# A change to a kernel

A Trainium2 kernel in Tile. Each change is traced through the code before it is run; then its result is given, and at the end why.

## The inputs

From the reference program:

~~~python
kernel_name = 'mk_adj_preln_d2_adj_512_f85b59'
def setup_inputs(seed: int = 0):
    np.random.seed(seed)
    _w = jnp.asarray
    def _rec_inputs():
        import jax
        import jax.numpy as jnp
        _gk = jax.random.key(seed)
        x = -0.0003929 + 0.9999 * jax.random.normal(jax.random.fold_in(_gk, 1), (128, 128, 512), jnp.float32)
        _w = (1.0 + jnp.arange(128, dtype=jnp.float32)) ** -0.5
        _w = _w / _w.mean()
        _pij = jnp.clip(0.0625 * _w[:, None] * _w[None, :], 0.0, 1.0)
        _a = jax.random.uniform(jax.random.fold_in(_gk, 2), (128, 128)) < _pij
        _a = jnp.logical_or(_a, jnp.swapaxes(_a, -1, -2))
        _a = jnp.logical_or(_a, jnp.eye(128, dtype=bool))
        _af = _a.astype(jnp.float32)
        _af = _af * jax.random.uniform(jax.random.fold_in(_gk, 3), (128, 128), jnp.float32, 0.05, 1)
        adj = _af
        return x, adj
    x, adj = _rec_inputs()
    def _L0_gnn_setup():
        import jax, jax.numpy as jnp
        import numpy as np
        B, N, F_IN, F_OUT = (16, 2048, 512, 512)
        key = jax.random.key(seed)
        k1, k2, k3 = jax.random.split(key, 3)
        x = jax.random.normal(k1, (B, N, F_IN), dtype=jnp.float32)
        adj = jax.random.uniform(k2, (N, N), dtype=jnp.float32)
        bound = np.sqrt(6.0 / F_OUT)
        weight = jax.random.uniform(k3, (F_IN, F_OUT), dtype=jnp.float32, minval=-bound, maxval=bound)
        bias = jnp.zeros((F_OUT,), dtype=jnp.float32)
        return {'x': x, 'adj': adj, 'weight': weight, 'bias': bias}
    _L0_gnn_all = _L0_gnn_setup()
    _L0_gnn_in = {k: v for k, v in _L0_gnn_all.items() if k in ('weight', 'bias', )}
    del _L0_gnn_all
    def _L1_gnn_setup():
        import jax, jax.numpy as jnp
        import numpy as np
        B, N, D, H = (4, 2048, 512, 8)
        HD = D // H
        key = jax.random.key(seed)
        ks = jax.random.split(key, 10)
        x = jax.random.normal(ks[0], (B, N, D), dtype=jnp.float32)
        adj = (jax.random.uniform(ks[1], (N, N)) < 0.1).astype(jnp.float32)
        s = 1.0 / np.sqrt(D)
        Wq = jax.random.normal(ks[2], (D, D), dtype=jnp.float32) * s
        Wk = jax.random.normal(ks[3], (D, D), dtype=jnp.float32) * s
        Wv = jax.random.normal(ks[4], (D, D), dtype=jnp.float32) * s
        Wo = jax.random.normal(ks[5], (D, D), dtype=jnp.float32) * s
        bq = jnp.zeros((D,), jnp.float32)
        bk = jnp.zeros((D,), jnp.float32)
        bv = jnp.zeros((D,), jnp.float32)
        bo = jnp.zeros((D,), jnp.float32)
        return {'x': x, 'adj': adj, 'Wq': Wq, 'bq': bq, 'Wk': Wk, 'bk': bk, 'Wv': Wv, 'bv': bv, 'Wo': Wo, 'bo': bo}
    _L1_gnn_all = _L1_gnn_setup()
    _L1_gnn_in = {k: v for k, v in _L1_gnn_all.items() if k in ('Wq', 'bq', 'Wk', 'bk', 'Wv', 'bv', 'Wo', 'bo', )}
    del _L1_gnn_all
    return {
        "x": x,
        "adj": adj,
        "L0_gnn_weight": _L0_gnn_in["weight"],
        "L0_gnn_bias": _L0_gnn_in["bias"],
        "L1_gnn_Wq": _L1_gnn_in["Wq"],
        "L1_gnn_bq": _L1_gnn_in["bq"],
        "L1_gnn_Wk": _L1_gnn_in["Wk"],
        "L1_gnn_bk": _L1_gnn_in["bk"],
        "L1_gnn_Wv": _L1_gnn_in["Wv"],
        "L1_gnn_bv": _L1_gnn_in["bv"],
        "L1_gnn_Wo": _L1_gnn_in["Wo"],
        "L1_gnn_bo": _L1_gnn_in["bo"],
    }
~~~

## The kernel

This version passes the check below.

~~~python
from contextlib import ExitStack
import concourse.bass as bass
import concourse.tile as tile
from concourse import mybir
from concourse.masks import make_identity
from concourse._compat import with_exitstack
F32 = mybir.dt.float32
AF = mybir.ActivationFunctionType
ALU = mybir.AluOpType
AX = mybir.AxisListType
EPS = 1e-5
NEG = 1e9
A11, A12, S1, A22, S2, S3, S4 = range(7)
W11, W21, W22, T1, T2, T3, T4 = range(7)
PRODUCTS = ((A11, W11), (A12, W21), (S1, T1), (S2, T2), (A22, T4), (S3, T3), (S4, W22))
@with_exitstack
def kernel_body(
    ctx: ExitStack,
    tc: tile.TileContext,
    x: bass.AP,
    adj: bass.AP,
    w0: bass.AP,
    b0: bass.AP,
    wq: bass.AP,
    bq: bass.AP,
    wk: bass.AP,
    bk: bass.AP,
    wv: bass.AP,
    bv: bass.AP,
    wo: bass.AP,
    bo: bass.AP,
    out: bass.AP,
):
    nc = tc.nc
    B, N, D = x.shape
    P = 128
    H = 8
    HD = D // H
    NC = D // P
    GB = 4
    NG = B // GB
    SCALE = HD ** -0.5
    const = ctx.enter_context(tc.tile_pool(name="const", bufs=1))
    xp = ctx.enter_context(tc.tile_pool(name="xp", bufs=8))
    hp = ctx.enter_context(tc.tile_pool(name="hp", bufs=3))
    op = ctx.enter_context(tc.tile_pool(name="op", bufs=1))
    qp = ctx.enter_context(tc.tile_pool(name="qp", bufs=1))
    ap = ctx.enter_context(tc.tile_pool(name="ap", bufs=3))
    tp = ctx.enter_context(tc.tile_pool(name="tp", bufs=2))
    sp = ctx.enter_context(tc.tile_pool(name="sp", bufs=6))
    ps_c = ctx.enter_context(tc.tile_pool(name="ps_c", bufs=4, space=bass.MemoryType.PSUM))
    ps_t = ctx.enter_context(tc.tile_pool(name="ps_t", bufs=2, space=bass.MemoryType.PSUM))
    ps_s = ctx.enter_context(tc.tile_pool(name="ps_s", bufs=1, space=bass.MemoryType.PSUM))
    def small_bank(name):
        return ps_t.tile([P, 512], F32, tag="bank", name=name)
    adj_sb = const.tile([P, N], F32, name="adj_sb")
    nc.sync.dma_start(adj_sb, adj)
    xts = {}
    def load_x(g):
        for half in range(2):
            t = xp.tile([P, 2, D], F32, tag="xt", name=f"xt_{g}_{half}")
            b = g * GB + 2 * half
            nc.sync.dma_start(t, x[b : b + 2].rearrange("b n f -> n b f"))
            xts[g, half] = t
    load_x(0)
    w_sb = {}
    w12 = {}
    def load_w(name, w):
        t = const.tile([P, 7, 2, 256], F32, name=f"w_{name}")
        u = hp.tile([P, 2, 256], F32, tag="h", name=f"w12_{name}")
        q = w.rearrange("(k c p) (o f) -> k o p c f", p=P, c=2, f=256)
        nc.scalar.dma_start(t[:, W11], q[0, 0])
        nc.scalar.dma_start(u, q[0, 1])
        nc.scalar.dma_start(t[:, W22], q[1, 1])
        nc.scalar.dma_start(t[:, W21], q[1, 0])
        w_sb[name], w12[name] = t, u
    def combine_w(name):
        t, u = w_sb[name], w12[name]
        nc.vector.tensor_tensor(t[:, T1], u, t[:, W11], ALU.subtract)
        nc.vector.tensor_tensor(t[:, T2], t[:, W22], t[:, T1], ALU.subtract)
        nc.vector.tensor_tensor(t[:, T3], t[:, W22], u, ALU.subtract)
        nc.vector.tensor_tensor(t[:, T4], t[:, W21], t[:, T2], ALU.subtract)
    def load_b(name, b):
        t = const.tile([P, D], F32, name=f"b_{name}")
        nc.scalar.dma_start(t, b.partition_broadcast(P))
        return t
    load_w("0", w0)
    b0_bc = load_b("0", b0)
    ident = const.tile([P, P], F32, name="ident")
    make_identity(nc, ident)
    mhalf = const.tile([P, 2], F32, name="mhalf")
    nc.vector.memset(mhalf, -0.5)
    deg = const.tile([P, 1], F32, name="deg")
    nc.vector.tensor_reduce(deg, adj_sb, AX.X, ALU.add)
    pos = const.tile([P, 1], F32, name="pos")
    nc.vector.tensor_scalar(pos, deg, 0.0, None, ALU.is_gt)
    degc = const.tile([P, 1], F32, name="degc")
    nc.vector.tensor_scalar(degc, deg, 1.1754944e-38, None, ALU.max)
    dis = const.tile([P, 1], F32, name="dis")
    nc.gpsimd.tensor_tensor(dis, degc, mhalf[:, 0:1], ALU.pow)
    disz = const.tile([P, 1], F32, name="disz")
    nc.vector.tensor_tensor(disz, dis, pos, ALU.mult)
    an = const.tile([P, N], F32, name="an")
    nc.vector.tensor_scalar(an, adj_sb, disz, None, ALU.mult)
    pt_an = small_bank("pt_an")
    nc.tensor.transpose(pt_an[:, :N], an, ident)
    ant = const.tile([P, N], F32, name="ant")
    nc.vector.tensor_scalar(ant, pt_an[:, :N], disz, None, ALU.mult)
    msk = const.tile([P, N], F32, name="msk")
    nc.vector.tensor_scalar(msk, adj_sb, 1.0, NEG, ALU.subtract, ALU.mult)
    combine_w("0")
    def norm_scale_shift(src, name):
        st = sp.tile([P, 2, 6], F32, tag="st", name=f"st_{name}")
        mv = sp.tile([P, 2, 2], F32, tag="mv", name=f"mv_{name}")
        for j in range(2):
            nc.vector.bn_stats(st[:, j, :], src[:, j, :])
            nc.vector.bn_aggr(mv[:, j, :], st[:, j, :])
        ve = sp.tile([P, 2], F32, tag="ve", name=f"ve_{name}")
        nc.vector.tensor_scalar(ve, mv[:, :, 1], EPS, None, ALU.add)
        rs = sp.tile([P, 2], F32, tag="rs", name=f"rs_{name}")
        nc.gpsimd.tensor_tensor(rs, ve, mhalf, ALU.pow)
        nb = sp.tile([P, 2], F32, tag="nb", name=f"nb_{name}")
        nc.vector.scalar_tensor_tensor(nb, mv[:, :, 0], -1.0, rs, ALU.mult, ALU.mult)
        return rs, nb
    def normalised(src, j, scale_shift, name):
        rs, nb = scale_shift
        h = hp.tile([P, D], F32, tag="h", name=name)
        nc.scalar.activation(h, src[:, j, :], AF.Relu, bias=nb[:, j : j + 1], scale=rs[:, j : j + 1])
        return h
    def add_bias(t, bias):
        nc.gpsimd.tensor_tensor(t, t, bias.unsqueeze(1).to_broadcast([P, 2, D]), ALU.add)
    def operands(name):
        return op.tile([P, 7, 2, 2, P], F32, tag=f"op_{name[0]}", name=f"op_{name}")
    def blocks_of(t, b):
        half, j = divmod(b, 2)
        return t[:, 2 * half : 2 * half + 2, :, j, :]
    def combine_a(t):
        nc.vector.tensor_tensor(t[:, S3], t[:, A11], t[:, S1], ALU.subtract)
        nc.vector.tensor_tensor(t[:, S1], t[:, S1], t[:, A22], ALU.add)
        nc.vector.tensor_tensor(t[:, S2], t[:, S1], t[:, A11], ALU.subtract)
        nc.vector.tensor_tensor(t[:, S4], t[:, A12], t[:, S2], ALU.subtract)
    def products(bank, a, w, n, first, weights_stay):
        i, k = PRODUCTS[n]
        for c in range(2):
            for r in range(2):
                if weights_stay:
                    lhsT, rhs = w[:, k, c, r * P : (r + 1) * P], a[:, i, c].rearrange("p j n -> p (j n)")
                else:
                    lhsT, rhs = a[:, i, c, r, :], w[:, k, c, :]
                nc.tensor.matmul(
                    bank[:, r, :],
                    lhsT,
                    rhs,
                    start=first and c == 0 and r == 0,
                    stop=True,
                    skip_group_check=True,
                )
    def projection(name, a, w, first_read, second_read, weights_stay):
        banks = {}
        def step(n):
            def bank(key):
                if key not in banks:
                    banks[key] = ps_c.tile([P, 2, 256], F32, tag="chain", name=f"c{key}_{name}")
                return banks[key]
            key = "abdacad"[n]
            fresh = key not in banks
            t = bank(key)
            products(t, a(), w_sb[w], n, fresh, weights_stay)
            if n == 0:
                first_read((0, 0), t)
            elif n == 1:
                second_read((0, 0), t)
            elif n == 2:
                first_read((1, 1), t)
            elif n == 3:
                first_read((0, 1), t)
            elif n == 4:
                first_read((1, 0), t)
            elif n == 5:
                second_read((1, 0), t)
                second_read((1, 1), t)
            else:
                second_read((0, 1), t)
        return [lambda n=n: step(n) for n in range(7)]
    scale1, op_a, op_h, op_o = {}, {}, {}, {}
    def ln1(g, half):
        scale1[g, half] = norm_scale_shift(xts[g, half], f"1_{g}_{half}")
    def gcn_mix(g, b):
        half, j = divmod(b, 2)
        if b == 0:
            op_a[g] = operands(f"a_{g}")
        h = normalised(xts[g, half], j, scale1[g, half], f"h_{g}_{b}")
        pa = small_bank(f"pa_{g}_{b}")
        for c in range(NC):
            nc.tensor.matmul(pa[:, c * P : (c + 1) * P], h[:, c * P : (c + 1) * P], ant, start=True, stop=True)
        nc.vector.tensor_copy(blocks_of(op_a[g], b), pa.rearrange("p (y c n) -> p y c n", y=2, c=2))
        if j == 1:
            add_bias(xts[g, half], b0_bc)
        if b == GB - 1:
            combine_a(op_a[g])
    def residual_reads(g):
        def read(block, bank):
            half, y = block
            t = xts[g, half][:, :, y * 256 : (y + 1) * 256]
            nc.vector.tensor_tensor(t, bank, t, ALU.add)
        return read
    def gcn_weight(g):
        read = residual_reads(g)
        return projection(f"w_{g}", lambda: op_a[g], "0", read, read, False)
    h2s = {}
    def ln2(g, half):
        t = xts[g, half]
        s = norm_scale_shift(t, f"2_{g}_{half}")
        h2s[g, half] = s
    def transpose_h(g, b):
        half, j = divmod(b, 2)
        if b == 0:
            op_h[g] = operands(f"h_{g}")
        h2 = normalised(xts[g, half], j, h2s[g, half], f"h2_{g}_{b}")
        pt = small_bank(f"pt_{g}_{b}")
        for c in range(NC):
            nc.tensor.transpose(pt[:, c * P : (c + 1) * P], h2[:, c * P : (c + 1) * P], ident)
        nc.scalar.copy(blocks_of(op_h[g], b), pt.rearrange("p (y c n) -> p y c n", y=2, c=2))
        if j == 1:
            add_bias(xts[g, half], bo_bc)
        if b == GB - 1:
            combine_a(op_h[g])
    qs, ks, vs = {}, {}, {}
    def qk(g, i):
        nm, store = (("q", qs), ("k", ks))[i]
        def region(block):
            half, y = block
            return store[g][:, 2 * y : 2 * y + 2, half * 256 : (half + 1) * 256]
        def first_read(block, bank):
            if g not in store:
                store[g] = qp.tile([P, NC, GB * P], F32, tag=nm, name=f"{nm}_{g}")
            dst = region(block)
            for r in range(2):
                oc = 2 * block[1] + r
                nc.scalar.activation(
                    dst[:, r, :], bank[:, r, :], AF.Identity, bias=bqk[:, i, oc : oc + 1], scale=1.0
                )
        def second_read(block, bank):
            dst = region(block)
            nc.vector.tensor_tensor(dst, bank, dst, ALU.add)
        return projection(f"{nm}_{g}", lambda: op_h[g], nm, first_read, second_read, True)
    def values(g):
        def region(block):
            half, y = block
            return vs[g][:, 2 * half : 2 * half + 2, y * 256 : (y + 1) * 256]
        def first_read(block, bank):
            if g not in vs:
                vs[g] = qp.tile([P, GB, D], F32, tag="v", name=f"v_{g}")
            nc.scalar.copy(region(block), bank)
        def second_read(block, bank):
            dst = region(block)
            nc.vector.tensor_tensor(dst, bank, dst, ALU.add)
        return projection(f"v_{g}", lambda: op_h[g], "v", first_read, second_read, False)
    atts, aTs = {}, {}
    def scores(g, b):
        cols = slice(b * P, (b + 1) * P)
        pss = ps_s.tile([P, 2, NC, P], F32, tag="pss", name=f"pss_{g}_{b}")
        for c in range(NC):
            for p in range(2):
                rows = slice(p * HD, (p + 1) * HD)
                nc.tensor.matmul(pss[:, p, c, :], qs[g][rows, c, cols], ks[g][rows, c, cols], start=True, stop=True)
        att = ap.tile([P, H, P], F32, tag="att", name=f"att_{g}_{b}")
        nc.vector.scalar_tensor_tensor(
            att,
            pss.rearrange("q p c k -> q (p c) k"),
            SCALE,
            msk.unsqueeze(1).to_broadcast([P, H, P]),
            ALU.mult,
            ALU.add,
        )
        nmx = sp.tile([P, H], F32, tag="nmx", name=f"nmx_{g}_{b}")
        nc.vector.tensor_reduce(nmx, att, AX.X, ALU.max, negate=True)
        sm = sp.tile([P, H], F32, tag="sm", name=f"sm_{g}_{b}")
        for h in range(H):
            nc.scalar.activation(
                att[:, h, :], att[:, h, :], AF.Exp, bias=nmx[:, h : h + 1], scale=1.0, accum_out=sm[:, h : h + 1]
            )
        rsm = sp.tile([P, H], F32, tag="rsm", name=f"rsm_{g}_{b}")
        nc.vector.reciprocal(rsm, sm)
        nc.gpsimd.tensor_tensor(att, att, rsm.unsqueeze(2).to_broadcast([P, H, P]), ALU.mult)
        atts[g, b] = att
    def transpose_att(g, b):
        att = atts.pop((g, b))
        aT = tp.tile([P, H, P], F32, tag="aT", name=f"aT_{g}_{b}")
        for p in range(2):
            pt = small_bank(f"paT_{g}_{b}_{p}")
            for c in range(NC):
                nc.tensor.transpose(pt[:, c * P : (c + 1) * P], att[:, p * NC + c, :], ident)
            dst = aT[:, p * NC : (p + 1) * NC, :].rearrange("k c q -> k (c q)")
            if p == 0:
                nc.scalar.copy(dst, pt)
            else:
                nc.vector.tensor_copy(dst, pt)
        aTs[g, b] = aT
    def attend(g, b):
        if b == 0:
            op_o[g] = operands(f"o_{g}")
        aT = aTs.pop((g, b))
        po = small_bank(f"po_{g}_{b}")
        for c in range(NC):
            for p in range(2):
                h = 2 * c + p
                nc.tensor.matmul(
                    po[p * HD : (p + 1) * HD, c * P : (c + 1) * P],
                    vs[g][:, b, h * HD : (h + 1) * HD],
                    aT[:, p * NC + c, :],
                    start=True,
                    stop=True,
                )
        nc.scalar.copy(blocks_of(op_o[g], b), po.rearrange("p (y c n) -> p y c n", y=2, c=2))
        if b == GB - 1:
            combine_a(op_o[g])
    def attention_out(g):
        read = residual_reads(g)
        return projection(f"y_{g}", lambda: op_o[g], "o", read, read, False)
    def store(g):
        for half in range(2):
            b = g * GB + 2 * half
            nc.sync.dma_start(out[b : b + 2].rearrange("b n f -> n b f"), xts.pop((g, half)))
    def small(t, place):
        n, a, p = t + 1, t, t - 1
        return {
            "W0": [(attend, p, 0)],
            "W1": [(transpose_h, a, 2)],
            "W2": [(transpose_att, p, 2)],
            "W3": [(transpose_h, a, 3)],
            "W4": [(attend, p, 1)],
            "W6": [(transpose_att, p, 3)],
            "Q0": [(attend, p, 2), (ln2, n, 0)],
            "Q1": [(ln2, n, 1), (ln1, n + 1, 0)],
            "Q2": [(ln1, n + 1, 1)],
            "Q3": [(attend, p, 3)],
            "K0": [(gcn_mix, n + 1, 0)],
            "K2": [(gcn_mix, n + 1, 1)],
            "K4": [(gcn_mix, n + 1, 2)],
            "K6": [(gcn_mix, n + 1, 3)],
            "V1": [(scores, a, 0)],
            "V5": [(scores, a, 1)],
            "Y1": [(transpose_att, a, 0)],
            "Y2": [(scores, a, 2)],
            "Y3": [(transpose_h, n, 0)],
            "Y5": [(transpose_att, a, 1), (transpose_h, n, 1)],
            "Y6": [(scores, a, 3)],
        }.get(place, [])
    def steps(t, place):
        for f, g, *rest in small(t, place):
            if 0 <= g < NG:
                f(g, *rest)
    with tc.manual_schedule(engines={mybir.EngineType.PE}):
        ln1(0, 0)
        ln1(0, 1)
        for b in range(GB):
            gcn_mix(0, b)
        for name, w in (("q", wq), ("k", wk), ("v", wv), ("o", wo)):
            load_w(name, w)
            if name == "q":
                bqk = const.tile([P, 2, NC], F32, name="bqk")
                with nc.allow_non_contiguous_dma(reason="two bias vectors, once"):
                    nc.scalar.dma_start(bqk[:, 0, :], bq.rearrange("(c p) -> p c", p=P))
                    nc.scalar.dma_start(bqk[:, 1, :], bk.rearrange("(c p) -> p c", p=P))
            if name == "o":
                bo_bc = load_b("o", bo)
                bv_c = const.tile([P, NC], F32, name="bv_c")
                with nc.allow_non_contiguous_dma(reason="one bias vector, once"):
                    nc.scalar.dma_start(bv_c, bv.rearrange("(c p) -> p c", p=P))
                bvb = hp.tile([P, NC, P], F32, tag="h", name="bvb")
                nc.vector.tensor_copy(bvb, bv_c.unsqueeze(2).to_broadcast([P, NC, P]))
                pb = small_bank("pb")
                t, u = w_sb["o"], w12["o"]
                for y, rows in enumerate(((t[:, W11], t[:, W21]), (u, t[:, W22]))):
                    for c in range(NC):
                        nc.tensor.matmul(
                            pb[:, y * 256 : (y + 1) * 256],
                            bvb[:, c, :],
                            rows[c // 2][:, c % 2, :],
                            start=(c == 0),
                            stop=(c == NC - 1),
                        )
                nc.vector.tensor_tensor(bo_bc, pb, bo_bc, ALU.add)
            combine_w(name)
        for t in range(-1, NG + 1):
            if 0 <= t + 2 < NG:
                load_x(t + 2)
            for kind, g, seven in (
                ("W", t + 1, gcn_weight),
                ("Q", t, lambda g: qk(g, 0)),
                ("K", t, lambda g: qk(g, 1)),
                ("V", t, values),
                ("Y", t - 1, attention_out),
            ):
                dense = seven(g) if 0 <= g < NG else [None] * 7
                for n in range(7):
                    steps(t, f"{kind}{n}")
                    if dense[n] is not None:
                        dense[n]()
            if 0 <= t - 1 < NG:
                store(t - 1)
_INS = [
    "x",
    "adj",
    "L0_gnn_weight",
    "L0_gnn_bias",
    "L1_gnn_Wq",
    "L1_gnn_bq",
    "L1_gnn_Wk",
    "L1_gnn_bk",
    "L1_gnn_Wv",
    "L1_gnn_bv",
    "L1_gnn_Wo",
    "L1_gnn_bo",
]
_OUTS = [((128, 128, 512), "float32")]
def kernel(**inputs):
    import numpy as _np
    import concourse.bacc as _bacc
    import concourse.tile as _tile
    from concourse import mybir as _mybir
    from concourse.bass_utils import run_bass_kernel_spmd as _run
    nc = _bacc.Bacc("TRN2", target_bir_lowering=False, num_devices=1)
    arrays, args = {}, []
    for name in _INS:
        a = _np.ascontiguousarray(inputs[name])
        arrays[f"in_{name}_dram"] = a
        args.append(nc.dram_tensor(f"in_{name}_dram", a.shape, _mybir.dt.from_np(a.dtype), kind="ExternalInput").ap())
    for i, (shape, dtype) in enumerate(_OUTS):
        dt = _mybir.dt.from_np(_np.dtype(dtype))
        args.append(nc.dram_tensor(f"out_{i}_dram", shape, dt, kind="ExternalOutput").ap())
    with _tile.TileContext(nc) as tc:
        kernel_body(tc, *args)
    r = _run(nc, [arrays], core_ids=[0])
    got = tuple(r.results[0][f"out_{i}_dram"] for i in range(len(_OUTS)))
    return got[0]
~~~

## The check

Each version is built for the chip and then run in the instruction-level simulator with its race detector on. The run must end, and the outputs must be finite and agree with the reference within bounds. A version can fail by a data race, a semaphore race, a deadlock, NaN or inf, wrong values, a read of memory that it has not written, or a refusal by the build. The simulator fills memory that was never written with NaN and refuses most reads of bytes that still belong to an earlier tile. Tile gives a tile its slot at its first write; tiles of one tag take their slots in the order in which the code first writes them, while other ready work may be reordered; a deadlock over slots is found when the kernel is built.

## Change 1, to the kernel above

~~~diff
--- before.py
+++ after.py
@@ -62,53 +62,80 @@
             b = g * GB + 2 * half
             nc.sync.dma_start(t, x[b : b + 2].rearrange("b n f -> n b f"))
             xts[g, half] = t
+    w_sb, w12 = {}, {}
+    def load_w(name, w, spare):
+        t = const.tile([P, 7, 2, 256], F32, name=f"w_{name}")
+        q = w.rearrange("(k c p) (o f) -> k o p c f", p=P, c=2, f=256)
+        nc.sync.dma_start(t[:, W11], q[0, 0])
+        nc.sync.dma_start(t[:, W21], q[1, 0])
+        nc.sync.dma_start(spare, q[0, 1])
+        nc.sync.dma_start(t[:, W22], q[1, 1])
+        w_sb[name], w12[name] = t, spare
+    def load_b(name, b):
+        t = const.tile([P, D], F32, name=f"b_{name}")
+        nc.sync.dma_start(t, b.partition_broadcast(P))
+        return t
+    spare = [ap.tile([P, 2, 2, 256], F32, tag="att", name=f"w12_{i}") for i in range(3)]
     load_x(0)
-    w_sb = {}
-    w12 = {}
-    def load_w(name, w):
-        t = const.tile([P, 7, 2, 256], F32, name=f"w_{name}")
-        u = hp.tile([P, 2, 256], F32, tag="h", name=f"w12_{name}")
-        q = w.rearrange("(k c p) (o f) -> k o p c f", p=P, c=2, f=256)
-        nc.scalar.dma_start(t[:, W11], q[0, 0])
-        nc.scalar.dma_start(u, q[0, 1])
-        nc.scalar.dma_start(t[:, W22], q[1, 1])
-        nc.scalar.dma_start(t[:, W21], q[1, 0])
-        w_sb[name], w12[name] = t, u
+    load_w("0", w0, spare[0][:, 0])
+    b0_bc = load_b("0", b0)
+    load_x(1)
+    load_w("q", wq, spare[1][:, 0])
+    bqk = const.tile([P, 2, NC], F32, name="bqk")
+    with nc.allow_non_contiguous_dma(reason="two bias vectors, once"):
+        nc.sync.dma_start(bqk[:, 0, :], bq.rearrange("(c p) -> p c", p=P))
+        nc.sync.dma_start(bqk[:, 1, :], bk.rearrange("(c p) -> p c", p=P))
+    load_w("k", wk, spare[1][:, 1])
+    load_w("o", wo, spare[2][:, 0])
+    bo_bc = load_b("o", bo)
+    bv_c = const.tile([P, NC], F32, name="bv_c")
+    with nc.allow_non_contiguous_dma(reason="one bias vector, once"):
+        nc.sync.dma_start(bv_c, bv.rearrange("(c p) -> p c", p=P))
+    load_w("v", wv, spare[2][:, 1])
+    ident = const.tile([P, P], F32, name="ident")
+    mhalf = const.tile([P, 2], F32, name="mhalf")
+    ant = const.tile([P, N], F32, name="ant")
+    msk = const.tile([P, N], F32, name="msk")
+    def constants():
+        make_identity(nc, ident)
+        nc.vector.memset(mhalf, -0.5)
+        deg = const.tile([P, 1], F32, name="deg")
+        nc.vector.tensor_reduce(deg, adj_sb, AX.X, ALU.add)
+        degc = const.tile([P, 1], F32, name="degc")
+        nc.vector.tensor_scalar(degc, deg, 1.1754944e-38, None, ALU.max)
+        dis = const.tile([P, 1], F32, name="dis")
+        nc.gpsimd.tensor_tensor(dis, degc, mhalf[:, 0:1], ALU.pow)
+        pos = const.tile([P, 1], F32, name="pos")
+        nc.vector.tensor_scalar(pos, deg, 0.0, None, ALU.is_gt)
+        nc.vector.tensor_scalar(msk, adj_sb, 1.0, NEG, ALU.subtract, ALU.mult)
+        disz = const.tile([P, 1], F32, name="disz")
+        nc.vector.tensor_tensor(disz, dis, pos, ALU.mult)
+        an = const.tile([P, N], F32, name="an")
+        nc.vector.tensor_scalar(an, adj_sb, disz, None, ALU.mult)
+        pt_an = small_bank("pt_an")
+        nc.tensor.transpose(pt_an[:, :N], an, ident)
+        nc.vector.tensor_scalar(ant, pt_an[:, :N], disz, None, ALU.mult)
     def combine_w(name):
         t, u = w_sb[name], w12[name]
         nc.vector.tensor_tensor(t[:, T1], u, t[:, W11], ALU.subtract)
         nc.vector.tensor_tensor(t[:, T2], t[:, W22], t[:, T1], ALU.subtract)
+        nc.vector.tensor_tensor(t[:, T4], t[:, W21], t[:, T2], ALU.subtract)
         nc.vector.tensor_tensor(t[:, T3], t[:, W22], u, ALU.subtract)
-        nc.vector.tensor_tensor(t[:, T4], t[:, W21], t[:, T2], ALU.subtract)
-    def load_b(name, b):
-        t = const.tile([P, D], F32, name=f"b_{name}")
-        nc.scalar.dma_start(t, b.partition_broadcast(P))
-        return t
-    load_w("0", w0)
-    b0_bc = load_b("0", b0)
-    ident = const.tile([P, P], F32, name="ident")
-    make_identity(nc, ident)
-    mhalf = const.tile([P, 2], F32, name="mhalf")
-    nc.vector.memset(mhalf, -0.5)
-    deg = const.tile([P, 1], F32, name="deg")
-    nc.vector.tensor_reduce(deg, adj_sb, AX.X, ALU.add)
-    pos = const.tile([P, 1], F32, name="pos")
-    nc.vector.tensor_scalar(pos, deg, 0.0, None, ALU.is_gt)
-    degc = const.tile([P, 1], F32, name="degc")
-    nc.vector.tensor_scalar(degc, deg, 1.1754944e-38, None, ALU.max)
-    dis = const.tile([P, 1], F32, name="dis")
-    nc.gpsimd.tensor_tensor(dis, degc, mhalf[:, 0:1], ALU.pow)
-    disz = const.tile([P, 1], F32, name="disz")
-    nc.vector.tensor_tensor(disz, dis, pos, ALU.mult)
-    an = const.tile([P, N], F32, name="an")
-    nc.vector.tensor_scalar(an, adj_sb, disz, None, ALU.mult)
-    pt_an = small_bank("pt_an")
-    nc.tensor.transpose(pt_an[:, :N], an, ident)
-    ant = const.tile([P, N], F32, name="ant")
-    nc.vector.tensor_scalar(ant, pt_an[:, :N], disz, None, ALU.mult)
-    msk = const.tile([P, N], F32, name="msk")
-    nc.vector.tensor_scalar(msk, adj_sb, 1.0, NEG, ALU.subtract, ALU.mult)
-    combine_w("0")
+    def output_bias():
+        bvb = hp.tile([P, NC, P], F32, tag="h", name="bvb")
+        nc.vector.tensor_copy(bvb, bv_c.unsqueeze(2).to_broadcast([P, NC, P]))
+        pb = small_bank("pb")
+        t, u = w_sb["o"], w12["o"]
+        for y, rows in enumerate(((t[:, W11], t[:, W21]), (u, t[:, W22]))):
+            for c in range(NC):
+                nc.tensor.matmul(
+                    pb[:, y * 256 : (y + 1) * 256],
+                    bvb[:, c, :],
+                    rows[c // 2][:, c % 2, :],
+                    start=(c == 0),
+                    stop=(c == NC - 1),
+                )
+        nc.vector.tensor_tensor(bo_bc, pb, bo_bc, ALU.add)
     def norm_scale_shift(src, name):
         st = sp.tile([P, 2, 6], F32, tag="st", name=f"st_{name}")
         mv = sp.tile([P, 2, 2], F32, tag="mv", name=f"mv_{name}")
@@ -129,16 +156,16 @@
         return h
     def add_bias(t, bias):
         nc.gpsimd.tensor_tensor(t, t, bias.unsqueeze(1).to_broadcast([P, 2, D]), ALU.add)
-    def operands(name):
-        return op.tile([P, 7, 2, 2, P], F32, tag=f"op_{name[0]}", name=f"op_{name}")
+    def operands(tag, name):
+        return op.tile([P, 7, 2, 2, P], F32, tag=tag, name=name)
     def blocks_of(t, b):
         half, j = divmod(b, 2)
         return t[:, 2 * half : 2 * half + 2, :, j, :]
-    def combine_a(t):
-        nc.vector.tensor_tensor(t[:, S3], t[:, A11], t[:, S1], ALU.subtract)
-        nc.vector.tensor_tensor(t[:, S1], t[:, S1], t[:, A22], ALU.add)
-        nc.vector.tensor_tensor(t[:, S2], t[:, S1], t[:, A11], ALU.subtract)
-        nc.vector.tensor_tensor(t[:, S4], t[:, A12], t[:, S2], ALU.subtract)
+    def combine_a(engine, t):
+        engine.tensor_tensor(t[:, S3], t[:, A11], t[:, S1], ALU.subtract)
+        engine.tensor_tensor(t[:, S1], t[:, S1], t[:, A22], ALU.add)
+        engine.tensor_tensor(t[:, S2], t[:, S1], t[:, A11], ALU.subtract)
+        engine.tensor_tensor(t[:, S4], t[:, A12], t[:, S2], ALU.subtract)
     def products(bank, a, w, n, first, weights_stay):
         i, k = PRODUCTS[n]
         for c in range(2):
@@ -188,16 +215,16 @@
     def gcn_mix(g, b):
         half, j = divmod(b, 2)
         if b == 0:
-            op_a[g] = operands(f"a_{g}")
+            op_a[g] = operands("op_o" if g == 1 else "op_a", f"op_a_{g}")
         h = normalised(xts[g, half], j, scale1[g, half], f"h_{g}_{b}")
         pa = small_bank(f"pa_{g}_{b}")
         for c in range(NC):
             nc.tensor.matmul(pa[:, c * P : (c + 1) * P], h[:, c * P : (c + 1) * P], ant, start=True, stop=True)
-        nc.vector.tensor_copy(blocks_of(op_a[g], b), pa.rearrange("p (y c n) -> p y c n", y=2, c=2))
+        nc.scalar.copy(blocks_of(op_a[g], b), pa.rearrange("p (y c n) -> p y c n", y=2, c=2))
         if j == 1:
             add_bias(xts[g, half], b0_bc)
         if b == GB - 1:
-            combine_a(op_a[g])
+            combine_a(nc.vector if g < 2 else nc.gpsimd, op_a[g])
     def residual_reads(g):
         def read(block, bank):
             half, y = block
@@ -215,7 +242,7 @@
     def transpose_h(g, b):
         half, j = divmod(b, 2)
         if b == 0:
-            op_h[g] = operands(f"h_{g}")
+            op_h[g] = operands("op_h", f"op_h_{g}")
         h2 = normalised(xts[g, half], j, h2s[g, half], f"h2_{g}_{b}")
         pt = small_bank(f"pt_{g}_{b}")
         for c in range(NC):
@@ -224,7 +251,7 @@
         if j == 1:
             add_bias(xts[g, half], bo_bc)
         if b == GB - 1:
-            combine_a(op_h[g])
+            combine_a(nc.vector, op_h[g])
     qs, ks, vs = {}, {}, {}
     def qk(g, i):
         nm, store = (("q", qs), ("k", ks))[i]
@@ -297,9 +324,12 @@
             else:
                 nc.vector.tensor_copy(dst, pt)
         aTs[g, b] = aT
-    def attend(g, b):
+    def attend(g, b0):
+        for b in (b0, b0 + 1):
+            attend_one(g, b)
+    def attend_one(g, b):
         if b == 0:
-            op_o[g] = operands(f"o_{g}")
+            op_o[g] = operands("op_o", f"op_o_{g}")
         aT = aTs.pop((g, b))
         po = small_bank(f"po_{g}_{b}")
         for c in range(NC):
@@ -314,90 +344,84 @@
                 )
         nc.scalar.copy(blocks_of(op_o[g], b), po.rearrange("p (y c n) -> p y c n", y=2, c=2))
         if b == GB - 1:
-            combine_a(op_o[g])
+            combine_a(nc.vector if g == NG - 1 else nc.gpsimd, op_o[g])
     def attention_out(g):
         read = residual_reads(g)
         return projection(f"y_{g}", lambda: op_o[g], "o", read, read, False)
     def store(g):
-        for half in range(2):
+        for half in (1, 0):
             b = g * GB + 2 * half
             nc.sync.dma_start(out[b : b + 2].rearrange("b n f -> n b f"), xts.pop((g, half)))
-    def small(t, place):
-        n, a, p = t + 1, t, t - 1
-        return {
-            "W0": [(attend, p, 0)],
-            "W1": [(transpose_h, a, 2)],
-            "W2": [(transpose_att, p, 2)],
-            "W3": [(transpose_h, a, 3)],
-            "W4": [(attend, p, 1)],
-            "W6": [(transpose_att, p, 3)],
-            "Q0": [(attend, p, 2), (ln2, n, 0)],
-            "Q1": [(ln2, n, 1), (ln1, n + 1, 0)],
-            "Q2": [(ln1, n + 1, 1)],
-            "Q3": [(attend, p, 3)],
-            "K0": [(gcn_mix, n + 1, 0)],
-            "K2": [(gcn_mix, n + 1, 1)],
-            "K4": [(gcn_mix, n + 1, 2)],
-            "K6": [(gcn_mix, n + 1, 3)],
-            "V1": [(scores, a, 0)],
-            "V5": [(scores, a, 1)],
-            "Y1": [(transpose_att, a, 0)],
-            "Y2": [(scores, a, 2)],
-            "Y3": [(transpose_h, n, 0)],
-            "Y5": [(transpose_att, a, 1), (transpose_h, n, 1)],
-            "Y6": [(scores, a, 3)],
-        }.get(place, [])
+    plan = {}
+    def at(slot, place, f, *args):
+        plan.setdefault((slot, place), []).append((f, *args))
+    for g in range(NG):
+        last = g == NG - 1
+        if g == 1:
+            for half in range(2):
+                at(-1, "W0", ln1, g, half)
+            for b in range(GB):
+                at(-1, ("W1", "W2", "W4", "W5")[b], gcn_mix, g, b)
+        elif g > 1:
+            at(g - 2, "Q1", ln1, g, 0)
+            at(g - 2, "Q2", ln1, g, 1)
+            for b in range(GB):
+                at(g - 2, ("K0", "K2", "K4", "K6")[b], gcn_mix, g, b)
+        at(g - 1, "Q0", ln2, g, 0)
+        at(g - 1, "Q0", ln2, g, 1)
+        for b in range(GB):
+            at(*((g, ("W3", "W4", "W5", "W6")[b]) if g == 0 else (g - (b < 2), ("Y2", "Y4", "W0", "W3")[b])), transpose_h, g, b)
+        for b in range(GB):
+            if b == 3 and not last:
+                at(g + 1, "W2", scores, g, b)
+                at(g + 1, "W2", attend, g, 0)
+                at(g + 1, "V0", attend, g, 2)
+            else:
+                at(g, ("V0", "V3", "V5", "Y0")[b] if last else ("V0", "V5", "Y3")[b], scores, g, b)
+        if last:
+            for b in range(3):
+                at(g, ("Y1", "Y3", "Y5")[b], transpose_att, g, b)
+            at(g, "Y6", attend, g, 0)
+            at(g + 1, "W0", transpose_att, g, 3)
+            at(g + 1, "W0", attend, g, 2)
+        else:
+            for b in range(GB):
+                at(g + b // 2, ("Y1", "Y5", "W4", "Q3")[b], transpose_att, g, b)
     def steps(t, place):
-        for f, g, *rest in small(t, place):
-            if 0 <= g < NG:
-                f(g, *rest)
+        for f, *args in plan.get((t, place), ()):
+            f(*args)
     with tc.manual_schedule(engines={mybir.EngineType.PE}):
-        ln1(0, 0)
-        ln1(0, 1)
-        for b in range(GB):
-            gcn_mix(0, b)
-        for name, w in (("q", wq), ("k", wk), ("v", wv), ("o", wo)):
-            load_w(name, w)
-            if name == "q":
-                bqk = const.tile([P, 2, NC], F32, name="bqk")
-                with nc.allow_non_contiguous_dma(reason="two bias vectors, once"):
-                    nc.scalar.dma_start(bqk[:, 0, :], bq.rearrange("(c p) -> p c", p=P))
-                    nc.scalar.dma_start(bqk[:, 1, :], bk.rearrange("(c p) -> p c", p=P))
-            if name == "o":
-                bo_bc = load_b("o", bo)
-                bv_c = const.tile([P, NC], F32, name="bv_c")
-                with nc.allow_non_contiguous_dma(reason="one bias vector, once"):
-                    nc.scalar.dma_start(bv_c, bv.rearrange("(c p) -> p c", p=P))
-                bvb = hp.tile([P, NC, P], F32, tag="h", name="bvb")
-                nc.vector.tensor_copy(bvb, bv_c.unsqueeze(2).to_broadcast([P, NC, P]))
-                pb = small_bank("pb")
-                t, u = w_sb["o"], w12["o"]
-                for y, rows in enumerate(((t[:, W11], t[:, W21]), (u, t[:, W22]))):
-                    for c in range(NC):
-                        nc.tensor.matmul(
-                            pb[:, y * 256 : (y + 1) * 256],
-                            bvb[:, c, :],
-                            rows[c // 2][:, c % 2, :],
-                            start=(c == 0),
-                            stop=(c == NC - 1),
-                        )
-                nc.vector.tensor_tensor(bo_bc, pb, bo_bc, ALU.add)
-            combine_w(name)
+        with tc.manual_schedule(
+            engines={mybir.EngineType.DVE, mybir.EngineType.Activation, mybir.EngineType.Pool}
+        ):
+            constants()
+            ln1(0, 0)
+            gcn_mix(0, 0)
+            gcn_mix(0, 1)
+            ln1(0, 1)
+            combine_w("0")
+            gcn_mix(0, 2)
+            gcn_mix(0, 3)
         for t in range(-1, NG + 1):
-            if 0 <= t + 2 < NG:
+            if 2 <= t + 2 < NG:
                 load_x(t + 2)
-            for kind, g, seven in (
+            for kind, g, dense_of in (
                 ("W", t + 1, gcn_weight),
                 ("Q", t, lambda g: qk(g, 0)),
                 ("K", t, lambda g: qk(g, 1)),
                 ("V", t, values),
                 ("Y", t - 1, attention_out),
             ):
-                dense = seven(g) if 0 <= g < NG else [None] * 7
+                dense = dense_of(g) if 0 <= g < NG else [None] * 7
                 for n in range(7):
                     steps(t, f"{kind}{n}")
                     if dense[n] is not None:
                         dense[n]()
+                if (t, kind) == (-1, "W"):
+                    combine_w("q")
+                    output_bias()
+                    for name in "kvo":
+                        combine_w(name)
             if 0 <= t - 1 < NG:
                 store(t - 1)
 _INS = [
~~~

### Trace

1. Hunks in order, without judgement.
   - Weights and setup: `load_w` writes its second block into a `spare` view. There are three `spare` tiles, tag "att", pool `ap` (bufs=3). All weight DMAs move to `nc.sync`, `load_x(1)` moves up, and setup becomes `constants()` and `output_bias()`.
   - `operands(tag, name)`; `combine_a(engine, t)`.
   - `gcn_mix`: group 1 takes tag "op_o", evacuation moves to ScalarE, and `combine_a` goes to GpSimd from g=2.
   - `attend(g, b0)` handles two batches, and its `combine_a` goes to GpSimd except for the last group.
   - `store` takes half 1 first. `small` becomes a `plan` table with a special branch for `last`.
   - The main section nests a second `manual_schedule` for three engines around the first steps, and places the weight combinations of q, k, v and o after W at t=-1.
   - The pool lines are not in the diff: `tp` bufs=2, `ps_t` bufs=2, `ps_s` bufs=1, `ps_c` bufs=4, `op` bufs=1, `sp` bufs=6.

2. Spares: is each byte written under its name before it is read? One spare is 2·2·256·4 = 4096 bytes per partition, the same as an `att` tile (8·128·4), so the tag does not grow. `load_w("0", w0, spare[0][:, 0])` through `load_w("v", wv, spare[2][:, 1])` write each view that is used. `spare[0][:, 1]` is neither written nor read. `combine_w` and `output_bias` read `u` as [P,2,256], which fits `rows[c // 2][:, c % 2, :]`. The first `att` is `scores(0, 0)` at (0, V0), and all the combines are traced at t=-1. Closed by `for name in "kvo": combine_w(name)` in the branch `(t, kind) == (-1, "W")`.

3. `combine_w` now writes T4 before T3. T4 reads W21 and T2; T3 reads W22 and u. Neither reads the other, so the swap closes.

4. New engines: GpSimd runs `combine_a` on `op` tiles, which are in SBUF. Of the on-chip memories, the Trainium skill bars GpSimd only from PSUM. ScalarE copies `pa` from PSUM to SBUF in fp32, which the skill's PSUM access table allows.

5. Tag "op_o" for group 1: `op_a[1]` is written at (-1, W1..W5) and read by `gcn_weight(1)` at t=0, W. The next user, `op_o[0]`, starts at (1, W2) in `attend(0, 0)`. `op_a[2]` takes "op_a" at (0, K0), after `gcn_weight(0)` at t=-1. No overlap.

6. Scale and shift tiles (`sp`, 6 slots per tag): a middle slot t adds `2_{t+1}` twice at Q0 and `1_{t+2}` at Q1 and Q2. The `2_{t+1}` pair is consumed at Y2, Y4 of t and W0, W3 of t+1; the `1_{t+2}` pair at K. Four are live at most, which closes against 6.

7. A middle group, g=10.
   - `scores` b=0,1,2 at (10, V0, V5, Y3) and b=3 at (11, W2).
   - `transpose_att` b=0,1 at (10, Y1, Y5), b=2 at (11, W4), b=3 at (11, Q3).
   - `attend(10, 0)` at (11, W2), `attend(10, 2)` at (11, V0).
   - `aT`: 0 and 1 fill two slots, W2 frees both, then 2 and 3 fill them and V0 frees them. Two slots suffice.
   - q and k of group 10 are last read at (11, W2), before Q of group 11. v is last read in the steps at V0, which run before `dense[0]` of `values(11)`.
   - At (11, V0), `attend(10, 2)` was appended in the earlier pass of the `g` loop, so it runs before `scores(11, 0)`.

8. The last group, g=31, scores: V0, V3, V5, Y0 make four `att` tiles for three slots before the first transpose at Y1. Can `att_31_3` block? Its first write is the VectorE `scalar_tensor_tensor`, which waits for `att_31_0`, released after the transposes at (31, Y1). Those TensorE transposes stand after the score matmuls and `dense[0]` of Y(30). Neither needs `att_31_3`: the score matmuls write `pss`, free after the read for b=2, and `dense[0]` needs a chain bank freed by reads traced in V. The transposes proceed, so this is a stall only.

9. The last group, `aT`: the lines are `for b in range(3): at(g, ("Y1", "Y3", "Y5")[b], transpose_att, g, b)` and then `at(g, "Y6", attend, g, 0)`. So three `aT` tiles are made before any is consumed, with `tp` at bufs=2.
   - Y1: `aT_31_0` takes slot 0, free since `attend(30, 2)` at (31, V0).
   - Y3: `aT_31_1` takes slot 1.
   - Y5: `aT_31_2` has no free slot. Its first write is `nc.scalar.copy(dst, pt)` for p=0; the copy for p=1 on VectorE writes the same tile. Both wait for `aT_31_0`.
   Is that a stall as in step 8? `aT_31_0` is released by its readers, the matmuls of `attend_one(31, 0)` at Y6. The question is whether those can start.

10. Banks at that moment: `transpose_att(31, 2)` writes `paT_31_2_0` and `paT_31_2_1`, each from `small_bank`, tag "bank", `ps_t` bufs=2. Both banks hold these tiles until the two copies into `aT_31_2` have read them. The next tile of the tag is `po_31_0`, first written by the matmuls of `attend_one(31, 0)`. At t=31 no `transpose_h` or `gcn_mix` stands between. The chain is:
    - `po_31_0` needs a bank, held by the `paT_31_2` pair;
    - that pair needs the copies into `aT_31_2`;
    - `aT_31_2` needs a slot, held by `aT_31_0` and `aT_31_1`;
    - `aT_31_0` needs the matmuls that write `po_31_0`; `aT_31_1` needs those of `po_31_1`, which come later.
    This is a cycle. TensorE keeps its written order under `manual_schedule(engines={mybir.EngineType.PE})`, and tiles of one tag are first written in code order, so `po_31_0` cannot pass the `paT_31_2` pair. Reordering ScalarE or VectorE supplies no slot.

11. Could another pool stand in? `dense[5]` and `dense[6]` of Y(30) use tag "chain" in `ps_c` and free neither a "bank" nor an "aT" slot. The old plan put `attend` for b=0 at W0, before `transpose_att` for b=2 at W2, so it kept two `aT` live. The cycle stands.

12. Remaining places. `attend(31, 0)` at Y6 would also write `op_o[31]` before `dense[6]` of Y(30) has read `op_o[30]`. That copy is on ScalarE and those matmuls do not need it, so it alone would only stall. `store` in order (1, 0) pops both halves. `load_x(0)` and `load_x(1)` stand in setup, and `if 2 <= t + 2 < NG` loads groups 2 to 31 once each. The effect of nested `manual_schedule` calls is not printed; the order inside that block has each producer before its consumer.

13. Weighing: steps 8 and 12 give stalls. The cycle of steps 9 and 10 follows from the slot counts and the fixed TensorE order, on every schedule, and is met in the slot allocation while the kernel is built, before any value is computed. The forecast is a deadlock over the "aT" and "bank" slots in the last group.

Verdict before the run: it deadlocks (chance of passing: 4 in 100).

### Result

The version deadlocked.

~~~text
DeadlockException: Deadlock detected!
Tile aT_31_2_17343 (needed by I-17349, InstTensorCopy from kernel.py::323) is waiting for a slot of tag 'aT' of pool 'tp' (bufs=2); all of that tag's slots are held by aT_31_0_17294, aT_31_1_17319.
Tile po_31_0_17363 (needed by I-17364, InstMatmult from kernel.py::338) is waiting for a slot of tag 'bank' of pool 'ps_t' (bufs=2); all of that tag's slots are held by paT_31_2_0_17344, paT_31_2_1_17350.
If the tiles on a line above must be live at the same time, raise bufs= for their tag or give some of them another tag.
  line 457, in kernel: with _tile.TileContext(nc) as tc:
~~~

## Trying a fix

Steps 9 and 10 found this fault: `aT_31_2` waits for `aT_31_0` or `aT_31_1` in tag 'aT' (bufs=2), while `po_31_0` waits for `paT_31_2_0` or `paT_31_2_1` in tag 'bank' (bufs=2). `attend(31, 0)` has to precede `transpose_att(31, 2)`.

~~~diff
--- before.py
+++ after.py
@@ -380,7 +380,8 @@
                 at(g, ("V0", "V3", "V5", "Y0")[b] if last else ("V0", "V5", "Y3")[b], scores, g, b)
         if last:
-            for b in range(3):
-                at(g, ("Y1", "Y3", "Y5")[b], transpose_att, g, b)
+            for b in range(2):
+                at(g, ("Y1", "Y3")[b], transpose_att, g, b)
             at(g, "Y6", attend, g, 0)
+            at(g + 1, "W0", transpose_att, g, 2)
             at(g + 1, "W0", transpose_att, g, 3)
             at(g + 1, "W0", attend, g, 2)
~~~

Only `aT_31_0` and `aT_31_1` are live when `attend(31, 0)` reads them at Y6. Its copies may wait for `op_o[30]`, but `dense[6]` of Y(30) follows without needing a bank. The third transpose comes after it, at W0 of t=32, so neither wait closes a cycle; moving the attend to Y4 would have closed one. Pool space is unchanged. A fault in values or a race that the build stop hid remains possible. Chance of passing: 91 in 100.

The patched version passed the check.

The run confirms that the placement ends the slot cycle; the patched version was not run on a chip. It cures the fault and gives up tracing the third transpose between products of Y(30). "has to precede" is false beyond two 'aT' slots: a third slot in `tp`, another place to mend, would let `aT_31_2` be written first and free the banks. No run tested that.

## Why change 1 failed

The rule comes from the code's bufs and the message: a third tile of a two-slot tag deadlocks when the work that would release the first two needs another slot that is held until the third tile is written.

The passing kernel kept `attend` for b=0 at "W0", ahead of `transpose_att` for b=2 at "W2".

On a chip. The build stops while the instructions are being ordered, so no program exists and nothing reaches a chip.

The trace in hindsight. Steps 9 and 10 decided it, and both hold.

Step 12 holds on "op_o", and its wait remains in the patched version: the copies into the new `op_o[31]` wait for `op_o[30]`, which `dense[6]` still reads, but TensorE does not wait there, since two banks hold `po_31_0` and `po_31_1` and `dense[6]` needs neither. Step 2 has a slip without effect: `combine_w("0")` is traced before the loop over t, not at t=-1, and still before `scores(0, 0)`.

Step 12 left the nested `manual_schedule` open; the patched version shows that it builds.

To carry over. When a pipeline's tail is re-planned, count for each tag the tiles written before the first consumer in the fixed TensorE order, and check whether that consumer's own output needs a slot, here a PSUM bank, that stays held until the blocked producer has run.
